# A change to a kernel

A Trainium2 kernel in raw Bass. Each change is traced through the code before it is run; then its result is given, and at the end why.

## The inputs

From the reference program:

~~~python
kernel_name = 'mk_gnn_preln_d2_gnn_r32_62fa8a'
~~~

The reference program's inputs, by name, type and shape:

~~~text
x: float32 [1250, 128]
src: int32 [20000]
dst: int32 [20000]
edge_attr_4: float32 [20000, 4]
L0_gnn_W: float32 [128, 128]
L0_gnn_b_W: float32 [128]
L0_gnn_a_src: float32 [128]
L0_gnn_a_dst: float32 [128]
L0_gnn_a_b: float32 [1]
L0_gnn_res_W: float32 [128, 128]
L0_gnn_res_b: float32 [128]
L0_gnn_Wi: float32 [384, 128]
L0_gnn_Wh_g: float32 [384, 128]
L0_gnn_bi: float32 [384]
L0_gnn_bh: float32 [384]
L1_gnn_W_edge: float32 [4, 128, 128]
L1_gnn_b_edge: float32 [4, 128]
L1_gnn_W_ih: float32 [384, 128]
L1_gnn_W_hh: float32 [384, 128]
L1_gnn_b_ih: float32 [384]
L1_gnn_b_hh: float32 [384]
~~~

## The kernel

This version passes the check below. Parts that the changes do not touch are left out, as marked.

~~~python
from contextlib import ExitStack
from collections import namedtuple
import numpy as np
import concourse.bass as bass
from concourse import mybir
ALU = mybir.AluOpType
ACT = mybir.ActivationFunctionType
AX = mybir.AxisListType
F32 = mybir.dt.float32
F16 = mybir.dt.float16
BF16 = mybir.dt.bfloat16
F8 = mybir.dt.float8e4
I32 = mybir.dt.int32
U16 = mybir.dt.uint16
P = 128
N = 1250
E = 20000
TYPES = 4
STEPS = 4
NT = -(-N // P)
NP = NT * P
LAST = N - (NT - 1) * P
ET = -(-E // P)
EFULL = E // P
EREST = E - EFULL * P
GROUP = 4
RING = 2 * GROUP
SLOW = 5
LANE_PART = 20
WIN = 64
SUB = WIN // 2
NW = NP // WIN
NS = NP // SUB
ETP = -(-ET // GROUP) * GROUP
assert ETP % LANE_PART == 0 and ETP % SLOW == 0
SLOTS = NW * ETP
CELLS = NT * WIN
HALF = CELLS // 2
CH = 256
NCH = NP // CH
BASE = 16
ROOM = 22627.0
UNIT = 512.0
LOW_NIBBLES = 0x0F0F
READY = 8
NG = (NCH + 1) // 2
SLOPE = 0.2
CEIL = 1e30
EPS = 1e-5
FAR = 1e30
LOWEST = -1e20
PAD_DST = 1 << 13
W_GAT, W_RES, W_GI, W_GH, W_IH, W_HH, W_EDGE, NWT = 0, 1, 2, 5, 8, 11, 14, 18
B_W, A_SRC, A_DST, B_RES, B_GI, B_GH, B_IH, B_HH, B_EDGE, NB = 0, 1, 2, 3, 4, 7, 10, 13, 16, 20
def build(nc, x, src, dst, attr, W, b_W, a_src, a_dst, a_b, res_W, res_b, Wi, Wh_g, bi, bh,
          W_edge, b_edge, W_ih, W_hh, b_ih, b_hh, out):
    with ExitStack() as ctx:
        def sb(name, shape, dt):
            return ctx.enter_context(nc.sbuf_tensor(name, shape, dt))
        def ps(name, shape, dt=F32):
            return ctx.enter_context(nc.psum_tensor(name, shape, dt))
        def sem(name):
            return ctx.enter_context(nc.semaphore(name))
        def sems(tag, names):
            return namedtuple("Semaphores", names)(*(sem(tag + n) for n in names.split()))
# ... lines 66 to 68 left out
        iota = sb("iota", [P, CELLS], F16)
# ... lines 70 to 82 left out
        def carve(shape, dt, size):
            lo, n = used[0], size * int(np.prod(shape))
            used[0] += n
            assert used[0] <= 2 * ETP * P
            v = store[:, lo // 2:(lo + n) // 2]
            if dt != BF16:
                v = v.bitcast(dt)
            names = "abcd"[:len(shape)]
            return v.rearrange(f"p ({' '.join(names)}) -> p {' '.join(names)}",
                               **dict(zip(names[1:], shape[1:]))) if len(shape) > 1 else v
# ... lines 93 to 117 left out
        half_hot = cell_hot[:].rearrange("p u c -> p (u c)")[:, 0:RING * HALF].rearrange("p (u c) -> p u c", u=RING)
# ... lines 119 to 123 left out
        count_sum = sb("count_sum", [P, NT], F32)
        excess = sb("excess", [P, NT * P], BF16)
# ... lines 126 to 136 left out
        absent = sb("absent", [P, NT * P], F32)
# ... lines 138 to 155 left out
        hn = sb("hn", [P, NT, P], F32)
        hT = sb("hT", [P, NP], F32)
        probT = sb("probT", [P, NP], F32)
# ... lines 159 to 161 left out
        proj = sb("proj", [P, 4], F32)
        dst_bias = sb("dst_bias", [P, 1], F32)
        Wh = sb("Wh", [P, NT, P + 1], F32)
        attn = sb("attn", [P, NT, P], F32)
        biasT = probT
        h1 = sb("h1", [P, NP], F32)
        edge_rows = sb("edge_rows", [P, TYPES * P], F32)
        edge_sq = sb("edge_sq", [P, TYPES], F32)
        edge_b = sb("edge_b", [P, TYPES], F32)
        edge_q = sb("edge_q", [P, 4], F32)
        edge_up = sb("edge_up", [P, 1], F32)
        edge_down = sb("edge_down", [P, 2], F32)
        squares = attn[:, 0:TYPES]
# ... lines 175 to 197 left out
        big = ps("big", [P, 4, 512])
        small = ps("small", [P, 4, 512])
        psA, psB, psC, psD = (small[:, q] for q in range(4))
        smallf = small[:].rearrange("p b c -> p (b c)")
        bigf = big[:].rearrange("p b c -> p (b c)")
        L = sems("ld_", "attr src dst x w0 w1 w2 w3 w4 w5 w6 bias ab out")
        C = sems("c_", "iota pads const ident ident16 free lane_no")
        S0 = sems("s0_", "chain lane_rows lanes_T lanes16 rows ranks ranks_T best best_T table fields_T fields b_diag "
                  "w_T w_sb bias_sb hn stats var rstd norm lanes "
                  "h_T h_sb b_cols proj_ps proj folded Wh_ps Wh s_ps s_rows s_flat s_dst s_lift")
        E1 = sems("e_", "sq link bound scale bias wide w_T w_sb spread rows_ps rows")
        K = sems("k_", "cellw taken pair slot window evac digits countT absent counted excess rowmax logit "
                 "lmax shift bent exps probs probT probsb agg denom recip attn")
        G = sems("g_", "a_ps aS gates rz z uu vv n dd ee h turn")
        T = sems("t_", "ps full hi lo")
        X = sems("x_", "ps sum stats mv var rstd norm hn hT_ps hT")
        F = sems("f_", "ps out")
        V = sems("v_", "total total_ps verdict general")
        Z = sems("z_", "start weights cells slot pair window counts sums kept biased zero nodes nodes_sb taken")
        block = ctx.enter_context(nc.Block())
        def fwin(f):
            return f.rearrange("p (i d) -> p i d", i=NT)
        def there(n):
            return not isinstance(n, int) or 0 <= n < NT
        def later(n, k=1):
            return not isinstance(n, int) or n >= k
        def edge_tiles(eng, j, ahead):
            word = eng.value_load(table[0:1, j:j + 1], min_val=0, max_val=65536 * (ETP + 1))
            first, second, tiles = eng.snap(word & 255), eng.snap((word >> 8) & 255), eng.snap(word >> 16)
            total = eng.alloc_register()
            eng.reg_mov(total, ahead + 2 * tiles)
            return (first, second, tiles, ahead), eng.snap(total, min_val=0, max_val=4 * NS * ETP)
        def sub_tile(first, k):
            return nc.s_assert_within(first + k, 0, ETP - GROUP, skip_runtime_bounds_check_because=
                                      "first is a tile of edges, and the groups from it on end within ETP")
        def slow_tile(s, J, t):
            return NT + (s * NT + J) * TYPES + t
        def slow_edges(n, half, k, u):
            return (n * 2 + half) * ETP + k * SLOW + u
        def cell_banks(layer, k):
            pair = k % 2 if layer == 1 else (0, 0, 0, 1, 0)[k]
            return ((big[:, 2], big[:, 3]), (psB, psC))[pair]
        def width(layer, c):
            return min(CH, N - c * CH) if layer == 1 else CH
        def gather_bank(s, c):
            return (psD, psA)[(NG * s + c // 2) % 2][:, c % 2 * CH:c % 2 * CH + width(1, c)]
        def nodes_bank(c):
            return big[:, c, 0:CH] if c < 2 else psA[:, 0:CH]
# ... lines 246 to 292 left out
            def norm_scale():
                pool.wait_ge(S0.var, 1)
                g.tensor_tensor(rstd[:], var_e[:], power[:], ALU.pow).then_inc(S0.rstd, 1)
# ... lines 296 to 314 left out
            def chunk_scale(y, c):
                i = slice(2 * c, 2 * c + 2)
                pool.wait_ge(X.var, y + 1)
                g.tensor_tensor(rstd[:, i], var_e[:, i], power[:, i], ALU.pow).then_inc(X.rstd, 1)
            def slow_cells(n, J):
                pool.wait_ge(Z.window, 2 * n + 1)
                for half in range(2):
                    last = g.tensor_tensor(cell_w[:, half], fields[:, 2],
                                           base_w[:, bass.ds(2 * J + half, 1)].to_broadcast([P, ETP]), ALU.subtract)
                last.then_inc(Z.cells, 1)
# ... lines 325 to 338 left out
        def _(act):
# ... lines 340 to 360 left out
            def layernorm_relu(tiles):
                for i in tiles:
                    last = a.activation(hn[:, i], xn[:, i], ACT.Relu, bias=nmr[:, i:i + 1],
                                        scale=rstd[:, i:i + 1])
                return last
            def evac(J, half):
                act.wait_ge(K.window, 2 * J + half + 1)
                if J > 0:
                    act.wait_ge(K.digits, J)
                o = packed.rearrange("p (i d) -> p i d", i=NT)[:, :, half * WIN:(half + 1) * WIN]
                a.copy(o.rearrange("p i (b d) -> p b i d", b=2),
                       big[:, 2 * half:2 * half + 2, 0:HALF].rearrange("p b (i d) -> p b i d", d=SUB)
                       ).then_inc(K.evac, 1)
            def absences(n):
                act.wait_ge(K.countT, n + 1)
                if later(n):
                    act.wait_ge(K.exps, n)
                a.activation(absent[:], smallf[:, 0:NP], ACT.Relu, bias=far[:, 0:1], scale=-FAR).then_inc(K.absent, 1)
            def counts_out(n, total=None):
                if later(n):
                    act.wait_ge(K.probs, n)
                a.activation(count[:], smallf[:, 0:NP], ACT.Copy, accum_out=total).then_inc(K.counted, 1)
            def excesses(n):
                act.wait_ge(K.counted, n + 1)
                if n > 0:
                    act.wait_ge(K.excess, n)
                a.activation(excess[:], count[:], ACT.Relu, bias=few[:, 0:1],
                             accum_out=excess_sum[:, n:n + 1]).then_inc(K.excess, 1)
            def exponentials(n):
                act.wait_ge(K.bent, n + 1)
                act.wait_ge(K.shift, n + 1)
                if later(n):
                    act.wait_ge(K.probT, n)
                a.activation(exp_a[:], bent[:], ACT.Exp, bias=shift_col[:, 0:1]).then_inc(K.exps, 1)
            def probs_out(n):
                act.wait_ge(K.probT, n + 1)
                if later(n):
                    act.wait_ge(K.agg, n)
                a.copy(probT[:], smallf[:, 0:NP]).then_inc(K.probsb, 1)
            def attn_out(n, J):
                act.wait_ge(K.recip, n + 1)
                a.activation(attn[:, bass.ds(J, 1)].rearrange("p a d -> p (a d)"), psD[:, 0:P], ACT.Copy,
                             scale=denom_r[:, 0:1]).then_inc(K.attn, 1)
            def turn(J):
                if there(J - 1):
                    evac(J - 1, 1)
                if there(J - 3):
                    probs_out(J - 3)
                if there(J - 4):
                    attn_out(J - 4, J - 4)
                if there(J - 2):
                    exponentials(J - 2)
                if there(J):
                    evac(J, 0)
                if there(J - 1):
                    absences(J - 1)
                    counts_out(J - 1, count_sum[:, J - 1:J])
                    excesses(J - 1)
            act.wait_ge(S0.w_T, 1)
            a.copy(w_gat[:, 0:P], psA[:, 0:P])
            a.copy(wT[:, W_RES], psA[:, P:2 * P]).then_inc(S0.w_sb, 1)
            a.copy(bcol[:], psA[:, 2 * P:2 * P + NB]).then_inc(S0.bias_sb, 1)
            act.wait_ge(C.const, 5)
            act.wait_ge(S0.bias_sb, 1)
# ... lines 425 to 427 left out
            act.wait_ge(S0.proj_ps, 1)
            a.copy(proj[:], psA[:, 0:4]).then_inc(S0.proj, 1)
            act.wait_ge(S0.proj, 1)
            act.wait_ge(L.ab, 16)
# ... lines 432 to 434 left out
            for k in range(3):
                act.wait_ge(S0.w_T, 2 + k)
                a.copy(wT[:, 2 + 4 * k:6 + 4 * k], big[:, k].rearrange("p (m o) -> p m o", o=P)).then_inc(S0.w_sb, 1)
            act.wait_ge(S0.norm, 1)
            layernorm_relu(range(NT)).then_inc(S0.hn, 1)
            act.wait_ge(S0.h_T, 1)
            a.copy(hT[:], smallf[:, 0:NP]).then_inc(S0.h_sb, 1)
            act.wait_ge(S0.Wh_ps, 1)
            act.wait_ge(S0.folded, 1)
            tiles3 = small[:, 0:3, 0:3 * (P + 1)].rearrange("p b (i o) -> p b i o", o=P + 1)
            a.copy(Wh[:, 0:9, 0:P].rearrange("p (b i) o -> p b i o", b=3), tiles3[:, :, :, 0:P])
            a.copy(Wh[:, 9, 0:P], psD[:, 0:P]).then_inc(S0.Wh, 1)
            a.activation(s_dst[:, 0:9].rearrange("p (b i) -> p b i", b=3), tiles3[:, :, :, P], ACT.Identity,
                         bias=dst_bias[:, 0:1])
# ... lines 449 to 473 left out
            def attention_in(g, c):
                act.wait_ge(G.a_ps, g + 1)
                if g >= 2:
                    act.wait_ge(G.gates, g - 1)
                a.activation(aS[:, g % 2], big[:, c % 2, 0:CH], ACT.Identity,
                             bias=bcol[:, B_RES:B_RES + 1]).then_inc(G.aS, 1)
            def cell_gates(layer, g, q, k, w, first=False):
                bank_rz, bank_n = cell_banks(layer, k)
                act.wait_ge(G.gates, g + 1)
                if not first:
                    act.wait_ge(G.ee, g - 1)
                a.activation(rz[:, q, 0, 0:w], bank_rz[:, 0:w], ACT.Tanh, bias=gb[:, layer, 0:1], scale=0.5)
                a.activation(hnb[:, q, 0:w], bank_n[:, CH:CH + w], ACT.Identity, bias=gb[:, layer, 3:4],
                             scale=0.5).then_inc(G.rz, 1)
                a.activation(rz[:, q, 1, 0:w], bank_rz[:, CH:CH + w], ACT.Tanh, bias=gb[:, layer, 1:2],
                             scale=0.5).then_inc(G.z, 1)
            def cell_new(g, q, w, first=False):
                act.wait_ge(G.vv, g + 1)
                if not first:
                    act.wait_ge(G.h, g - 1)
                a.activation(nn[:, q, 0:w], vv[:, q, 0:w], ACT.Tanh).then_inc(G.n, 1)
            def first_gates(c):
                cell_gates(0, c, c % 2, c, CH, c < 2)
            def first_new(c):
                cell_new(c, c % 2, CH, c < 2)
            def second_norm(y, c):
                act.wait_ge(X.norm, y + 1)
                for i in (2 * c, 2 * c + 1):
                    last = a.activation(hn[:, i], x1[:, i], ACT.Relu, bias=nmr[:, i:i + 1], scale=rstd[:, i:i + 1])
                last.then_inc(X.hn, 1)
            def second_h(y, c):
                act.wait_ge(X.hT_ps, y + 1)
                a.copy(h1[:, c * CH:(c + 1) * CH], big[:, c % 2, 0:CH]).then_inc(X.hT, 1)
            def split_hi(s, i):
                act.wait_ge(T.full, NT * s + i + 1)
                a.copy(m16[s % 2][:, i, 0], full[:, i % 2]).then_inc(T.hi, 1)
            evac(NT - 1, 1)
            probs_out(NT - 3)
# ... lines 512 to 557 left out
            def slow_counts(n):
                act.wait_ge(Z.window, 2 * n + 3)
                o = count32.rearrange("p (i d) -> p i d", i=NT)
                for half in range(2):
                    last = a.copy(o[:, :, half * WIN:(half + 1) * WIN].rearrange("p i (b d) -> p b i d", b=2),
                                  big[:, 2 * half:2 * half + 2, 0:HALF].rearrange("p b (i d) -> p b i d", d=SUB))
                last.then_inc(Z.counts, 1)
            def step(s):
                for c in range(NCH):
                    g = NCH * (s + 1) + c
                    cell_gates(1, g, g % 2, g, width(1, c))
                    cell_new(g, g % 2, width(1, c))
                    if s < STEPS - 1:
                        for i in ((), (0, 1, 2, 3), (), (4, 5, 6, 7), (8, 9))[c]:
                            split_hi(s + 1, i)
# ... lines 573 to 610 left out
        def _(dve):
            v = nc.vector
            n = [0]
            def link(ins):
                n[0] += 1
                ins.then_inc(S0.chain, 1)
                dve.wait_ge(S0.chain, n[0])
# ... lines 618 to 661 left out
            def edge_scales():
                dve.wait_ge(E1.bound, 1)
                up, down = edge_up[:].bitcast(I32), edge_down[:, 0:1].bitcast(I32)
                link(v.tensor_scalar(edge_up[:], edge_q[:, 3:4], ROOM, None, ALU.mult))
                link(v.tensor_scalar(up, up, 23, 23, ALU.logical_shift_right, ALU.logical_shift_left))
                v.tensor_scalar(down, up, -1.0, float(263 << 23), ALU.mult, ALU.add).then_inc(E1.scale, 1)
            def window_cells(j, half):
                if j >= 2:
                    dve.wait_ge(K.pair, ends[j - 2])
                v.tensor_scalar(cell_w[:, half], fields[:, 2], -float(CELLS * j), None, ALU.add).then_inc(K.cellw, 1)
            dve.wait_ge(S0.stats, 1)
            v.tensor_scalar(var_e[:], mv[:, :, 1], EPS, None, ALU.add).then_inc(S0.var, 1)
            dve.wait_ge(S0.best_T, 1)
            dve.wait_ge(C.const, 5)
            up, down = (psB[0:1, q * NS:(q + 1) * NS].rearrange("p (w b) -> p w b", b=2) for q in range(2))
# ... lines 677 to 686 left out
            link(v.scalar_tensor_tensor(rg_n[:, 2], begin[:, :, 1], 256.0, begin[:, :, 0], ALU.mult, ALU.add))
            v.scalar_tensor_tensor(table[:], tiles_of, 65536.0, rg_n[:, 2], ALU.mult, ALU.add).then_inc(S0.table, 1)
            dve.wait_ge(S0.fields, 2)
            window_cells(0, 0)
# ... lines 691 to 700 left out
            def gate_biases():
                dve.wait_ge(S0.bias_sb, 1)
                for l, (gi, gh) in enumerate(((B_GI, B_GH), (B_IH, B_HH))):
                    link(v.tensor_tensor(gb[:, l, 0:2], bcol[:, gi:gi + 2], bcol[:, gh:gh + 2], ALU.add))
                    v.tensor_scalar(gb[:, l, 0:2], gb[:, l, 0:2], 0.5, None, ALU.mult)
                    v.tensor_copy(gb[:, l, 2:3], bcol[:, gi + 2:gi + 3])
                    link(v.tensor_scalar(gb[:, l, 3:4], bcol[:, gh + 2:gh + 3], 0.5, None, ALU.mult))
            def one_hots(j, half, tiles_of):
                first, second, tiles, ahead = tiles_of
                dve.wait_ge(K.cellw, j + 1)
                dve.sem_inc(K.taken, 1)
                with dve.Fori(0, tiles, GROUP) as k:
                    before = dve.snap(ahead + 2 * k)
                    for b, begin in enumerate((first, second)):
                        tile = sub_tile(begin, k)
                        for u in range(0, GROUP, 2):
                            dve.wait_ge(K.slot, before + b * GROUP + u + 2)
                            for q in (u, u + 1):
                                last = v.tensor_scalar(half_hot[:, b * GROUP + q], iota[:, b * HALF:(b + 1) * HALF],
                                                       cell_w[:, half, bass.ds(tile + q, 1)],
                                                       fields[:, 1, bass.ds(tile + q, 1)],
                                                       ALU.is_equal, ALU.mult)
                            last.then_inc(K.pair, 2)
            def read_digits(n):
                dve.wait_ge(K.evac, 2 * n + 2)
                pk = packed.rearrange("p (i d) -> p i d", i=NT)
                v.tensor_scalar(nibbles[:, 0, :, n * P:(n + 1) * P], pk, LOW_NIBBLES, None, ALU.bitwise_and)
                v.tensor_scalar(nibbles[:, 1, :, n * P:(n + 1) * P], pk, 4, LOW_NIBBLES,
                                ALU.logical_shift_right, ALU.bitwise_and).then_inc(K.digits, 1)
            def row_max(n, J):
                dve.wait_ge(K.absent, n + 1)
                if not isinstance(n, int):
                    dve.sem_inc(Z.taken, 1)
                v.tensor_tensor_reduce(masked[:], s_rows[:], absent[:], 1.0, LOWEST, ALU.subtract, ALU.max,
                                       top_col[:, 0:1]).then_inc(K.rowmax, 1)
                dve.wait_ge(K.rowmax, n + 1)
                sd = s_dst[:, bass.ds(J, 1)]
                v.scalar_tensor_tensor(bent[:], masked[:], s_lift[:, bass.ds(J, 1)], s_flat[:], ALU.add,
                                       ALU.max).then_inc(K.bent, 1)
                v.scalar_tensor_tensor(logit_col[:], top_col[:], s_low[:, 0:1], sd, ALU.max, ALU.add).then_inc(K.logit, 1)
                dve.wait_ge(K.logit, n + 1)
                v.scalar_tensor_tensor(lmax_col[:], logit_col[:], SLOPE, logit_col[:], ALU.mult,
                                       ALU.max).then_inc(K.lmax, 1)
                dve.wait_ge(K.lmax, n + 1)
                if later(n):
                    dve.wait_ge(K.exps, n)
                v.scalar_tensor_tensor(shift_col[:], sd, SLOPE, lmax_col[:], ALU.mult,
                                       ALU.subtract).then_inc(K.shift, 1)
            def weigh(n):
                dve.wait_ge(K.exps, n + 1)
                dve.wait_ge(K.counted, n + 1)
                v.scalar_tensor_tensor(exp_a[:], exp_a[:], CEIL, count[:], ALU.min, ALU.mult).then_inc(K.probs, 1)
            def reciprocals(n):
                dve.wait_ge(K.agg, n + 1)
                v.tensor_scalar(denom[:], psD[:, P:P + 1], 1e-30, None, ALU.max).then_inc(K.denom, 1)
                dve.wait_ge(K.denom, n + 1)
                if later(n):
                    dve.wait_ge(K.attn, n)
                v.reciprocal(denom_r[:], denom[:]).then_inc(K.recip, 1)
            def next_range(j):
                if j < NW:
                    ranges[j], ends[j] = edge_tiles(dve, j, ends[j - 1])
            def turn(J):
                if there(J):
                    one_hots(2 * J, 0, ranges[2 * J])
                if there(J - 1):
                    read_digits(J - 1)
                if there(J + 1):
                    window_cells(2 * J + 2, 0)
                if there(J - 2):
                    weigh(J - 2)
                next_range(2 * J + 1)
                next_range(2 * J + 2)
                if there(J):
                    one_hots(2 * J + 1, 1, ranges[2 * J + 1])
                if there(J - 1):
                    row_max(J - 1, J - 1)
                if there(J + 1):
                    window_cells(2 * J + 3, 1)
                if there(J - 3):
                    reciprocals(J - 3)
            dve.wait_ge(S0.table, 1)
            ranges, ends = {}, {-1: 0}
            next_range(0)
            for J in range(NT):
                turn(J)
                if J == 0:
                    gate_biases()
                    dve.wait_ge(S0.s_dst, 1)
# ... lines 790 to 795 left out
            def totals():
                dve.wait_ge(K.counted, NT)
                dve.wait_ge(K.excess, NT)
                v.tensor_reduce(total[:, 0:1], count_sum[:], AX.X, ALU.add)
                v.tensor_reduce(total[:, 1:2], excess_sum[:], AX.X, ALU.add).then_inc(V.total, 1)
            def verdicts():
                dve.wait_ge(V.total_ps, 1)
                v.tensor_scalar(verdict[:, 0:1], psA[0:1, 0:1], float(E), None, ALU.not_equal)
                v.tensor_scalar(verdict[:, 1:2], psA[0:1, 1:2], 0.0, None, ALU.is_gt).then_inc(V.verdict, 1)
                dve.wait_ge(V.verdict, 1)
                v.tensor_tensor(general[:], verdict[:, 0:1], verdict[:, 1:2], ALU.max).then_inc(V.general, 1)
            def cell_front(layer, g, q, k, w, first=False):
                dve.wait_ge(G.rz, g + 1)
                if later(g):
                    dve.wait_ge(G.vv, g)
                v.scalar_tensor_tensor(uu[:, 0:w], rz[:, q, 0, 0:w], 1.0, hnb[:, q, 0:w], ALU.add,
                                       ALU.mult).then_inc(G.uu, 1)
                dve.wait_ge(G.uu, g + 1)
                if not first:
                    dve.wait_ge(G.n, g - 1)
                v.scalar_tensor_tensor(vv[:, q, 0:w], cell_banks(layer, k)[1][:, 0:w], gb[:, layer, 2:3], uu[:, 0:w],
                                       ALU.add, ALU.add).then_inc(G.vv, 1)
            def cell_back(layer, c, g, q, w):
                h = (hT, h1)[layer]
                cs = slice(c * CH, c * CH + w)
                dve.wait_ge(G.n, g + 1)
                v.tensor_tensor(dd[:, 0:w], h[:, cs], nn[:, q, 0:w], ALU.subtract).then_inc(G.dd, 1)
                dve.wait_ge(G.dd, g + 1)
                dve.wait_ge(G.z, g + 1)
                v.scalar_tensor_tensor(ee[:, 0:w], rz[:, q, 1, 0:w], 1.0, dd[:, 0:w], ALU.add,
                                       ALU.mult).then_inc(G.ee, 1)
                dve.wait_ge(G.ee, g + 1)
                v.scalar_tensor_tensor(h1[:, cs], ee[:, 0:w], 0.5, nn[:, q, 0:w], ALU.mult,
                                       ALU.add).then_inc(G.h, 1)
            def first_front(c):
                cell_front(0, c, c % 2, c, CH, c < 2)
            def first_back(c):
                cell_back(0, c, c, c % 2, CH)
            def layer_sum(y, c):
                i = slice(2 * c, 2 * c + 2)
                dve.wait_ge(X.ps, y + 1)
                v.tensor_tensor(x1[:, i], xn[:, i], nodes_bank(c).rearrange("p (i d) -> p i d", d=P),
                                ALU.add).then_inc(X.sum, 1)
                dve.wait_ge(X.sum, y + 1)
                for i in (2 * c, 2 * c + 1):
                    last = v.bn_stats(stats[:, i], x1[:, i])
                last.then_inc(X.stats, 1)
            def variances(y, c):
                dve.wait_ge(X.stats, y + 1)
                for i in (2 * c, 2 * c + 1):
                    last = v.bn_aggr(mv[:, i], stats[:, i])
                last.then_inc(X.mv, 1)
                dve.wait_ge(X.mv, y + 1)
                i = slice(2 * c, 2 * c + 2)
                v.tensor_scalar(var_e[:, i], mv[:, i, 1], EPS, None, ALU.add).then_inc(X.var, 1)
            def second_norm(y, c):
                i = slice(2 * c, 2 * c + 2)
                dve.wait_ge(X.rstd, y + 1)
                v.scalar_tensor_tensor(nmr[:, i], mv[:, i, 0], -1.0, rstd[:, i], ALU.mult, ALU.mult).then_inc(X.norm, 1)
            def features_in(s, i):
                n = NT * s + i
                dve.wait_ge(T.ps, n + 1)
                if n >= 2:
                    dve.wait_ge(T.lo, n - 1)
                v.tensor_tensor(full[:, i % 2], big[:, i % 2], edge_rows[:], ALU.add).then_inc(T.full, 1)
            def split_lo(s, i):
                dve.wait_ge(T.hi, NT * s + i + 1)
                v.tensor_tensor(m16[s % 2][:, i, 1], full[:, i % 2], m16[s % 2][:, i, 0],
                                ALU.subtract).then_inc(T.lo, 1)
            read_digits(NT - 1)
            weigh(NT - 2)
            first_front(0)
            row_max(NT - 1, NT - 1)
            reciprocals(NT - 3)
            first_back(0)
            totals()
            layer_sum(0, 0)
# ... lines 873 to 931 left out
            def outputs(c):
                dve.wait_ge(F.ps, c + 1)
                v.tensor_tensor(xn[:, 2 * c:2 * c + 2], x1[:, 2 * c:2 * c + 2],
                                big[:, c % 2, 0:CH].rearrange("p (i d) -> p i d", d=P), ALU.add).then_inc(F.out, 1)
            def messages_in(s, c, g):
                w = width(1, c)
                dve.wait_ge(G.a_ps, g + 1)
                dve.wait_ge(G.gates, g - 1)
                v.tensor_scalar(aS[:, g % 2, 0:w], gather_bank(s, c), edge_down[:, 0:1], None,
                                ALU.mult).then_inc(G.aS, 1)
            def step(s):
                g = NCH * (s + 1)
                def front(c):
                    cell_front(1, g + c, (g + c) % 2, g + c, width(1, c))
                def back(c):
                    cell_back(1, c, g + c, (g + c) % 2, width(1, c))
                def features(*tiles):
                    if s < STEPS - 1:
                        for i in tiles:
                            features_in(s + 1, i)
                def splits(*tiles):
                    if s < STEPS - 1:
                        for i in tiles:
                            split_lo(s + 1, i)
                def out_chunk(c):
                    if s == STEPS - 1:
                        outputs(c)
# ... lines 959 to 988 left out
            def slow_messages_in(c, g, q):
                dve.wait_ge(G.a_ps, g + 1)
                dve.wait_ge(G.gates, g - 1)
                v.scalar_tensor_tensor(aS[:, q], psA[:, 0:CH], edge_down[:, 1:2], biasT[:, c * CH:(c + 1) * CH],
                                       ALU.mult, ALU.add).then_inc(G.aS, 1)
# ... lines 994 to 1043 left out
        def _(pe):
# ... lines 1045 to 1064 left out
            def spans():
                for lo in range(0, NP, 512):
                    yield lo, min(NP, lo + 512)
# ... lines 1068 to 1082 left out
            mm(psA[:, 2:4], b_cols[:], bcol[:, A_SRC:A_DST + 1], start=True, stop=True,
               skip_group_check=True).then_inc(S0.proj_ps, 1)
            pe.wait_ge(S0.table, 1)
            pe.wait_ge(S0.fields, 2)
            pe.wait_ge(S0.proj, 1)
            pe.wait_ge(S0.hn, 1)
            for i in range(NT):
                last = t_.transpose(smallf[:, i * P:(i + 1) * P], hn[:, i], ident[:])
# ... lines 1091 to 1099 left out
            def score_rows():
                pe.wait_ge(S0.Wh, 1)
                pe.wait_ge(S0.s_dst, 1)
                for lo, hi in spans():
                    last = mm(smallf[:, lo:hi], a_rows[:], hT[:, lo:hi], start=True, stop=True)
                last.then_inc(S0.s_ps, 1)
            def window(j, half, tiles_of):
                if later(j, 2):
                    pe.wait_ge(K.evac, j - 1)
                for b in range(2):
                    mm(big[:, 2 * half + b, 0:2], zero16[:, 0:P], zero16[:, 0:2], start=True, stop=False,
                       skip_group_check=True)
                first, second, tiles, ahead = tiles_of
                with pe.Fori(0, tiles, GROUP) as k:
                    before = pe.snap(ahead + 2 * k)
                    for b, begin in enumerate((first, second)):
                        tile = sub_tile(begin, k)
                        for u in range(0, GROUP, 2):
                            pe.wait_ge(K.pair, before + b * GROUP + u + 2)
                            for q in (u, u + 1):
                                last = mm(big[:, 2 * half + b, 0:HALF],
                                          lane_hot[:, :, bass.ds(tile + q, 1)].rearrange("p l a -> p (l a)"),
                                          half_hot[:, b * GROUP + q], start=False, stop=False, skip_group_check=True)
                            last.then_inc(K.slot, 2)
                for b in range(2):
                    last = mm(big[:, 2 * half + b, 0:2], zero16[:, 0:P], zero16[:, 0:2], start=False, stop=True,
                              skip_group_check=True)
                last.then_inc(K.window, 1)
            def count_turn(n):
                pe.wait_ge(K.digits, n + 1)
                if n >= 2:
                    pe.wait_ge(K.probsb, n - 1)
                else:
                    pe.wait_ge(S0.s_rows, 1)
                for i in range(NT):
                    for q in range(TYPES):
                        last = mm(smallf[:, i * P:(i + 1) * P], A8[:, q // 2, i, n * P:(n + 1) * P, q % 2], ident16[:],
                                  start=(q == 0), stop=(q == TYPES - 1), skip_group_check=True)
                last.then_inc(K.countT, 1)
            def prob_turn(n, counted):
                pe.wait_ge(K.probs, n + 1)
                pe.wait_ge(K.absent, counted)
                pe.wait_ge(K.counted, counted)
                for i in range(NT):
                    last = t_.transpose(smallf[:, i * P:(i + 1) * P], exp_a[:, i * P:(i + 1) * P], ident[:])
                last.then_inc(K.probT, 1)
            def aggregate(n):
                pe.wait_ge(K.probsb, n + 1)
                if later(n):
                    pe.wait_ge(K.attn, n)
                for i in range(NT):
                    last = mm(psD[:, 0:P + 1], probT[:, i * P:(i + 1) * P], Wh[:, i], start=(i == 0),
                              stop=(i == NT - 1), skip_group_check=True)
                last.then_inc(K.agg, 1)
            def edge_weights():
                pe.wait_ge(E1.wide, 1)
                for t in range(TYPES):
                    last = t_.transpose(psD[:, t * P:(t + 1) * P], wn[:, W_EDGE + t], ident[:])
                last.then_inc(E1.w_T, 1)
            def edge_biases():
                pe.wait_ge(E1.w_sb, 1)
                pe.wait_ge(E1.spread, 1)
                mm(psD, ones[:], spread.rearrange("p t o -> p (t o)"), start=True, stop=True).then_inc(E1.rows_ps, 1)
            ahead = [0]
            def next_window(j, half):
                tiles_of, ahead[0] = edge_tiles(pe, j, ahead[0])
                window(j, half, tiles_of)
            def turn(J):
                if there(J):
                    next_window(2 * J, 0)
                if J == 0:
                    score_rows()
                if there(J - 1):
                    count_turn(J - 1)
                if there(J - 3):
                    aggregate(J - 3)
                if there(J):
                    next_window(2 * J + 1, 1)
                if there(J - 2):
                    prob_turn(J - 2, min(J, NT))
            pe.wait_ge(S0.lanes, 1)
            pe.wait_ge(C.ident16, 1)
            pe.wait_ge(S0.w_sb, 4)
            pe.sem_inc(K.slot, RING)
            for J in range(NT):
                turn(J)
                if J == 1:
                    edge_weights()
                if J == 2:
                    edge_biases()
                    pe.wait_ge(E1.rows, 1)
            def gates_h(layer, g, c, k):
                h = (hT, h1)[layer][:, c * CH:c * CH + width(layer, c)]
                wh, w = (W_GH, W_HH)[layer], width(layer, c)
                bank_rz, bank_n = cell_banks(layer, k)
                mm(bank_n[:, CH:CH + w], wT[:, wh + 2], h, start=True, stop=True, skip_group_check=True)
                mm(bank_rz[:, 0:w], wT[:, wh], h, start=True, stop=False, skip_group_check=True)
                mm(bank_rz[:, CH:CH + w], wT[:, wh + 1], h, start=False, stop=False, skip_group_check=True)
            def gates_x(layer, g, c, k, q):
                wx, w = (W_GI, W_IH)[layer], width(layer, c)
                bank_rz, bank_n = cell_banks(layer, k)
                a = aS[:, q, 0:w]
                pe.wait_ge(G.aS, g + 1)
                mm(bank_rz[:, 0:w], wT[:, wx], a, start=False, stop=True, skip_group_check=True)
                mm(bank_n[:, 0:w], wT[:, wx + 2], a, start=True, stop=True, skip_group_check=True)
                mm(bank_rz[:, CH:CH + w], wT[:, wx + 1], a, start=False, stop=True,
                   skip_group_check=True).then_inc(G.gates, 1)
            def cell_free(g):
                pe.wait_ge(G.vv, g + 1)
                pe.wait_ge(G.z, g + 1)
            def residual(c, attended):
                pe.wait_ge(K.attn, attended)
                mm(big[:, c % 2, 0:CH], wT[:, W_RES], hT[:, c * CH:(c + 1) * CH], start=True, stop=False,
                   skip_group_check=True)
                for i in range(2):
                    last = mm(big[:, c % 2, i * P:(i + 1) * P], attn[:, 2 * c + i], ident[:], start=False, stop=(i == 1),
                              skip_group_check=True)
                last.then_inc(G.a_ps, 1)
            def nodes_turn(g, c):
                pe.wait_ge(G.h, g + 1)
                for i in range(2):
                    last = t_.transpose(nodes_bank(c)[:, i * P:(i + 1) * P],
                                        h1[:, c * CH + i * P:c * CH + (i + 1) * P], ident[:])
                last.then_inc(X.ps, 1)
            def hidden_turn(y, c):
                pe.wait_ge(X.hn, y + 1)
                for i in range(2):
                    last = t_.transpose(big[:, c % 2, i * P:(i + 1) * P], hn[:, 2 * c + i], ident[:])
                last.then_inc(X.hT_ps, 1)
            def features(s, i):
                if s == 0:
                    pe.wait_ge(X.hT, i // 2 + 1)
                else:
                    pe.wait_ge(G.h, NCH * s + i // 2 + 1)
                    pe.wait_ge(T.full, NT * s + i - 1)
                mm(big[:, i % 2], h1[:, i * P:(i + 1) * P], wT[:, W_EDGE:NWT].rearrange("p t o -> p (t o)"),
                   start=True, stop=True).then_inc(T.ps, 1)
# ... lines 1237 to 1247 left out
                            last = mm(bank[:, 0:w], m16[s % 2][:, i, part, t * P:(t + 1) * P],
                                      A8[:, t % 2, i, lo:lo + w, t // 2],
                                      start=(i == 0 and part == 0 and t == 0),
                                      stop=(i == NT - 1 and part == 1 and t == TYPES - 1), skip_group_check=True)
                if tiles[-1] == NT - 1:
                    last.then_inc(G.a_ps, end - first)
            residual(0, 2)
            pe.wait_ge(K.evac, NW)
            gates_h(0, 0, 0, 0)
            count_turn(NT - 1)
            aggregate(NT - 3)
            gates_x(0, 0, 0, 0, 0)
            prob_turn(NT - 2, NT)
# ... lines 1261 to 1336 left out
            def slow_count_turn(n, J):
                pe.wait_ge(Z.counts, J + 2)
                pe.wait_ge(K.probsb, n)
                for i in range(NT):
                    last = t_.transpose(smallf[:, i * P:(i + 1) * P], count32[:, i * P:(i + 1) * P], ident[:])
                last.then_inc(K.countT, 1)
            def out_turn(c, g):
                pe.wait_ge(G.h, g + 1)
                for i in range(2):
                    last = t_.transpose(big[:, c % 2, i * P:(i + 1) * P],
                                        h1[:, c * CH + i * P:c * CH + (i + 1) * P], ident[:])
                last.then_inc(F.ps, 1)
# ... lines 1349 to 1351 left out
                def next_features(*tiles):
                    if more:
                        for i in tiles:
                            features(s + 1, i)
                def cells_h(c):
                    cell_free(g + c - 2)
                    gates_h(1, g + c, c, g + c)
                def cells_x(c):
                    gates_x(1, g + c, c, g + c, (g + c) % 2)
                def out_chunk(c):
                    if not more:
                        if c >= 2:
                            pe.wait_ge(F.out, c - 1)
                        out_turn(c, g + c)
# ... lines 1366 to 1473 left out
INPUTS = ["x", "src", "dst", "edge_attr_4", "L0_gnn_W", "L0_gnn_b_W", "L0_gnn_a_src", "L0_gnn_a_dst",
# ... lines 1475 to 1477 left out
def kernel(**inputs):
# ... lines 1479 to 1483 left out
    for name in INPUTS:
        a = np.ascontiguousarray(inputs[name])
        arrays["in_" + name] = a
        args.append(nc.dram_tensor("in_" + name, a.shape, mybir.dt.from_np(a.dtype), kind="ExternalInput").ap())
    o = nc.dram_tensor("out_0", (N, P), F32, kind="ExternalOutput").ap()
# ... lines 1489 to 1491 left out
~~~

## The check

Each version is built for the chip and then run in the instruction-level simulator with its race detector on. The run must end, and the outputs must be finite and agree with the reference within bounds. A version can fail by a data race, a semaphore race, a deadlock, NaN or inf, wrong values, a read of memory that it has not written, or a refusal by the build. The simulator fills memory that was never written with NaN and refuses most reads of bytes that still belong to an earlier tile.

## Change 1, to the kernel above

~~~diff
--- before.py
+++ after.py
@@ -165,6 +165,7 @@
         attn = sb("attn", [P, NT, P], F32)
         biasT = probT
         h1 = sb("h1", [P, NP], F32)
+        half_hots = (half_hot, h1[:].bitcast(BF16).rearrange("p (u c) -> p u c", u=RING))
         edge_rows = sb("edge_rows", [P, TYPES * P], F32)
         edge_sq = sb("edge_sq", [P, TYPES], F32)
         edge_b = sb("edge_b", [P, TYPES], F32)
@@ -206,7 +207,7 @@
                   "w_T w_sb bias_sb hn stats var rstd norm lanes "
                   "h_T h_sb b_cols proj_ps proj folded Wh_ps Wh s_ps s_rows s_flat s_dst s_lift")
         E1 = sems("e_", "sq link bound scale bias wide w_T w_sb spread rows_ps rows")
-        K = sems("k_", "cellw taken pair slot window evac digits countT absent counted excess rowmax logit "
+        K = sems("k_", "cellw taken pair_a pair_b slot_a slot_b window evac digits countT absent counted excess rowmax logit "
                  "lmax shift bent exps probs probT probsb agg denom recip attn")
         G = sems("g_", "a_ps aS gates rz z uu vv n dd ee h turn")
         T = sems("t_", "ps full hi lo")
@@ -219,6 +220,8 @@
             return f.rearrange("p (i d) -> p i d", i=NT)
         def there(n):
             return not isinstance(n, int) or 0 <= n < NT
+        def probs_place(n):
+            return hn[:].rearrange("p i d -> p (i d)") if isinstance(n, int) and n % 2 == 0 else probT[:]
         def later(n, k=1):
             return not isinstance(n, int) or n >= k
         def edge_tiles(eng, j, ahead):
@@ -394,9 +397,11 @@
                 a.activation(exp_a[:], bent[:], ACT.Exp, bias=shift_col[:, 0:1]).then_inc(K.exps, 1)
             def probs_out(n):
                 act.wait_ge(K.probT, n + 1)
-                if later(n):
+                if not isinstance(n, int):
                     act.wait_ge(K.agg, n)
-                a.copy(probT[:], smallf[:, 0:NP]).then_inc(K.probsb, 1)
+                elif n >= 2:
+                    act.wait_ge(K.agg, n - 1)
+                a.copy(probs_place(n), smallf[:, 0:NP]).then_inc(K.probsb, 1)
             def attn_out(n, J):
                 act.wait_ge(K.recip, n + 1)
                 a.activation(attn[:, bass.ds(J, 1)].rearrange("p a d -> p (a d)"), psD[:, 0:P], ACT.Copy,
@@ -406,15 +411,16 @@
                     evac(J - 1, 1)
                 if there(J - 3):
                     probs_out(J - 3)
+                if there(J - 2):
+                    exponentials(J - 2)
                 if there(J - 4):
                     attn_out(J - 4, J - 4)
-                if there(J - 2):
-                    exponentials(J - 2)
+                if there(J - 1):
+                    absences(J - 1)
+                    counts_out(J - 1, count_sum[:, J - 1:J])
                 if there(J):
                     evac(J, 0)
                 if there(J - 1):
-                    absences(J - 1)
-                    counts_out(J - 1, count_sum[:, J - 1:J])
                     excesses(J - 1)
             act.wait_ge(S0.w_T, 1)
             a.copy(w_gat[:, 0:P], psA[:, 0:P])
@@ -498,6 +504,7 @@
                 cell_new(c, c % 2, CH, c < 2)
             def second_norm(y, c):
                 act.wait_ge(X.norm, y + 1)
+                act.wait_ge(K.agg, NT - 1)
                 for i in (2 * c, 2 * c + 1):
                     last = a.activation(hn[:, i], x1[:, i], ACT.Relu, bias=nmr[:, i:i + 1], scale=rstd[:, i:i + 1])
                 last.then_inc(X.hn, 1)
@@ -667,7 +674,7 @@
                 v.tensor_scalar(down, up, -1.0, float(263 << 23), ALU.mult, ALU.add).then_inc(E1.scale, 1)
             def window_cells(j, half):
                 if j >= 2:
-                    dve.wait_ge(K.pair, ends[j - 2])
+                    dve.wait_ge((K.pair_a, K.pair_b)[half], ends[j - 2])
                 v.tensor_scalar(cell_w[:, half], fields[:, 2], -float(CELLS * j), None, ALU.add).then_inc(K.cellw, 1)
             dve.wait_ge(S0.stats, 1)
             v.tensor_scalar(var_e[:], mv[:, :, 1], EPS, None, ALU.add).then_inc(S0.var, 1)
@@ -707,6 +714,7 @@
                     link(v.tensor_scalar(gb[:, l, 3:4], bcol[:, gh + 2:gh + 3], 0.5, None, ALU.mult))
             def one_hots(j, half, tiles_of):
                 first, second, tiles, ahead = tiles_of
+                slot, pair = ((K.slot_a, K.pair_a), (K.slot_b, K.pair_b))[half]
                 dve.wait_ge(K.cellw, j + 1)
                 dve.sem_inc(K.taken, 1)
                 with dve.Fori(0, tiles, GROUP) as k:
@@ -714,13 +722,13 @@
                     for b, begin in enumerate((first, second)):
                         tile = sub_tile(begin, k)
                         for u in range(0, GROUP, 2):
-                            dve.wait_ge(K.slot, before + b * GROUP + u + 2)
+                            dve.wait_ge(slot, before + b * GROUP + u + 2)
                             for q in (u, u + 1):
-                                last = v.tensor_scalar(half_hot[:, b * GROUP + q], iota[:, b * HALF:(b + 1) * HALF],
+                                last = v.tensor_scalar(half_hots[half][:, b * GROUP + q], iota[:, b * HALF:(b + 1) * HALF],
                                                        cell_w[:, half, bass.ds(tile + q, 1)],
                                                        fields[:, 1, bass.ds(tile + q, 1)],
                                                        ALU.is_equal, ALU.mult)
-                            last.then_inc(K.pair, 2)
+                            last.then_inc(pair, 2)
             def read_digits(n):
                 dve.wait_ge(K.evac, 2 * n + 2)
                 pk = packed.rearrange("p (i d) -> p i d", i=NT)
@@ -759,28 +767,28 @@
                 v.reciprocal(denom_r[:], denom[:]).then_inc(K.recip, 1)
             def next_range(j):
                 if j < NW:
-                    ranges[j], ends[j] = edge_tiles(dve, j, ends[j - 1])
+                    ranges[j], ends[j] = edge_tiles(dve, j, ends[j - 2])
             def turn(J):
+                if there(J - 1):
+                    read_digits(J - 1)
                 if there(J):
                     one_hots(2 * J, 0, ranges[2 * J])
-                if there(J - 1):
-                    read_digits(J - 1)
                 if there(J + 1):
                     window_cells(2 * J + 2, 0)
+                if there(J - 4):
+                    reciprocals(J - 4)
                 if there(J - 2):
                     weigh(J - 2)
                 next_range(2 * J + 1)
                 next_range(2 * J + 2)
                 if there(J):
                     one_hots(2 * J + 1, 1, ranges[2 * J + 1])
+                if there(J + 1):
+                    window_cells(2 * J + 3, 1)
                 if there(J - 1):
                     row_max(J - 1, J - 1)
-                if there(J + 1):
-                    window_cells(2 * J + 3, 1)
-                if there(J - 3):
-                    reciprocals(J - 3)
             dve.wait_ge(S0.table, 1)
-            ranges, ends = {}, {-1: 0}
+            ranges, ends = {}, {-2: 0, -1: 0}
             next_range(0)
             for J in range(NT):
                 turn(J)
@@ -863,6 +871,7 @@
                 v.tensor_tensor(m16[s % 2][:, i, 1], full[:, i % 2], m16[s % 2][:, i, 0],
                                 ALU.subtract).then_inc(T.lo, 1)
             read_digits(NT - 1)
+            reciprocals(NT - 4)
             weigh(NT - 2)
             first_front(0)
             row_max(NT - 1, NT - 1)
@@ -1110,17 +1119,18 @@
                     mm(big[:, 2 * half + b, 0:2], zero16[:, 0:P], zero16[:, 0:2], start=True, stop=False,
                        skip_group_check=True)
                 first, second, tiles, ahead = tiles_of
+                slot, pair = ((K.slot_a, K.pair_a), (K.slot_b, K.pair_b))[half]
                 with pe.Fori(0, tiles, GROUP) as k:
                     before = pe.snap(ahead + 2 * k)
                     for b, begin in enumerate((first, second)):
                         tile = sub_tile(begin, k)
                         for u in range(0, GROUP, 2):
-                            pe.wait_ge(K.pair, before + b * GROUP + u + 2)
+                            pe.wait_ge(pair, before + b * GROUP + u + 2)
                             for q in (u, u + 1):
                                 last = mm(big[:, 2 * half + b, 0:HALF],
                                           lane_hot[:, :, bass.ds(tile + q, 1)].rearrange("p l a -> p (l a)"),
-                                          half_hot[:, b * GROUP + q], start=False, stop=False, skip_group_check=True)
-                            last.then_inc(K.slot, 2)
+                                          half_hots[half][:, b * GROUP + q], start=False, stop=False, skip_group_check=True)
+                            last.then_inc(slot, 2)
                 for b in range(2):
                     last = mm(big[:, 2 * half + b, 0:2], zero16[:, 0:P], zero16[:, 0:2], start=False, stop=True,
                               skip_group_check=True)
@@ -1148,7 +1158,7 @@
                 if later(n):
                     pe.wait_ge(K.attn, n)
                 for i in range(NT):
-                    last = mm(psD[:, 0:P + 1], probT[:, i * P:(i + 1) * P], Wh[:, i], start=(i == 0),
+                    last = mm(psD[:, 0:P + 1], probs_place(n)[:, i * P:(i + 1) * P], Wh[:, i], start=(i == 0),
                               stop=(i == NT - 1), skip_group_check=True)
                 last.then_inc(K.agg, 1)
             def edge_weights():
@@ -1160,27 +1170,28 @@
                 pe.wait_ge(E1.w_sb, 1)
                 pe.wait_ge(E1.spread, 1)
                 mm(psD, ones[:], spread.rearrange("p t o -> p (t o)"), start=True, stop=True).then_inc(E1.rows_ps, 1)
-            ahead = [0]
+            ahead = [0, 0]
             def next_window(j, half):
-                tiles_of, ahead[0] = edge_tiles(pe, j, ahead[0])
+                tiles_of, ahead[half] = edge_tiles(pe, j, ahead[half])
                 window(j, half, tiles_of)
             def turn(J):
+                if there(J - 1):
+                    count_turn(J - 1)
                 if there(J):
                     next_window(2 * J, 0)
                 if J == 0:
                     score_rows()
-                if there(J - 1):
-                    count_turn(J - 1)
-                if there(J - 3):
-                    aggregate(J - 3)
                 if there(J):
                     next_window(2 * J + 1, 1)
                 if there(J - 2):
                     prob_turn(J - 2, min(J, NT))
+                if there(J - 3):
+                    aggregate(J - 3)
             pe.wait_ge(S0.lanes, 1)
             pe.wait_ge(C.ident16, 1)
             pe.wait_ge(S0.w_sb, 4)
-            pe.sem_inc(K.slot, RING)
+            pe.sem_inc(K.slot_a, RING)
+            pe.sem_inc(K.slot_b, RING)
             for J in range(NT):
                 turn(J)
                 if J == 1:
@@ -1251,6 +1262,7 @@
                                       stop=(i == NT - 1 and part == 1 and t == TYPES - 1), skip_group_check=True)
                 if tiles[-1] == NT - 1:
                     last.then_inc(G.a_ps, end - first)
+            pe.wait_ge(K.evac, NW - 1)
             residual(0, 2)
             pe.wait_ge(K.evac, NW)
             gates_h(0, 0, 0, 0)
~~~

### Trace

1. The diff, hunk by hunk.
 - `half_hots`: adds a second one-hot ring, a BF16 view of `h1`.
 - Semaphores: `pair`/`slot` become `pair_a`/`pair_b`/`slot_a`/`slot_b`.
 - `probs_place`: even integer n uses `hn`, all other n use `probT`.
 - `probs_out`: waits on `K.agg` at n-1 from n = 2.
 - Act `turn`: `exponentials` moves before `attn_out`; `absences` and `counts_out` move before `evac(J, 0)`.
 - `second_norm`: new wait `K.agg >= NT - 1`.
 - `window_cells`, `one_hots`, `window`: per-half semaphores and ring.
 - `next_range` and `ahead`: accumulate per half.
 - DVE `turn`: `read_digits` first, `reciprocals(J - 4)`, `row_max` last; the tail adds `reciprocals(NT - 4)`.
 - `aggregate`: reads `probs_place(n)`.
 - PE `turn`: `count_turn` first, `aggregate` last; two slot seeds; wait `K.evac >= NW - 1` before `residual(0, 2)`.

2. Shape of the new ring. NP = 1280, CELLS = 640, HALF = 320, RING = 8. `h1` is 1280 × 4 = 5120 B per partition, or 2560 BF16; 8 × 320 = 2560. The view fits exactly and adds no space. One-hot values are powers of 16, as exact in BF16 as needed. SBUF operands on VectorE and PE are legal.

3. Is a one-hot slot rewritten before its matmul has read it? Each trip adds 2 four times to `pair`, 8 per GROUP of 4, which is `2 * tiles` per window. For half 0, window 0, trip 0: `before` = 0, `slot_a` = 8, and the waits are 2, 4, 6, 8; all pass. Trip 1: waits 10, 12, 14, 16, each needing two matmuls that freed the same slots. Window 2 starts at `ends[0]`, and `slot_a` stands at 8 plus all consumed in window 0. PE uses `ahead[half]`, DVE `ends[j - 2]`: the same sums. The seed `{-2: 0, -1: 0}` serves j = 0 and 1. Window 19 continues from `ends[17]`. The two sides agree.

4. Does `window_cells` wait on the right count? `window_cells(2J+2, 0)` reads `ends[2J]`, set by `next_range(2J)` in turn J-1, or by the initial call for J = 0. `window_cells(2J+3, 1)` reads `ends[2J+1]`, set earlier in the same turn. Both have matching parity. `K.cellw` still rises in window order.

5. Does `h1` hold anything else during the loop? The printed writers are `cell_back` and `second_h`. The first, `first_back(0)`, waits `G.n >= 1`, behind `G.gates`, whose matmuls follow window 19 on PE. The Trainium skill states that matmuls complete in program order, so the ring reads are over. Aliases in the left-out lines cannot be judged.

6. Probability buffers. `probs_out(0)` writes `hn`; it waits `K.probT`, set by a PE transpose queued after the prologue transposes that read `hn`. `probs_out(2)` waits `K.agg >= 1`, so `aggregate(0)` has read `hn`. `probs_out(3)` waits 2, covering `aggregate(1)` on `probT`. `probs_out(8)` waits 7, covering `aggregate(6)`. `aggregate(n)` waits `K.probsb >= n + 1`. Register-valued n keeps `probT` and the old wait.

7. `second_norm` overwrites `hn`. The last even reader is `aggregate(8)`, which makes `K.agg` 9 = NT - 1. The bytes are covered. Could the wait deadlock? It needs `aggregate(8)` ahead of `hidden_turn(0, 0)` on PE, and `probs_out(8)` and `attn_out(7)` ahead of `second_norm` on Act. Those calls lie in left-out tail lines, so this stays unsettled there, with no failure in the printed lines.

8. Does the new order of a middle turn, J = 5, deadlock?
 - PE `count_turn(4)` needs `digits >= 5` and `probsb >= 3`. DVE reads digits first, after `evac(4, 1)`, Act's first action; `probs_out(2)` is its second and needs `prob_turn(2)` from PE turn 4.
 - PE window 10 needs `evac >= 9`, done in turn 4. DVE `one_hots(10)` runs with it.
 - Act `exponentials(3)` needs `bent` and `shift` 4, from `row_max(3)` in DVE turn 4, and `probT >= 3`, done.
 - Act `attn_out(1)` needs `recip >= 2`: DVE `reciprocals(1)`, after `one_hots(10)`, needs `aggregate(1)` from PE turn 4.
 - Act `absences(4)` needs `count_turn(4)`; `counts_out(4)` needs `probs >= 4`, DVE `weigh(3)`, which waits on `exponentials(3)`, earlier on Act.
 - PE window 11 needs `evac >= 10`. `prob_turn(3)` needs `absent` and `counted` 5. `aggregate(2)` needs `probsb >= 3` and `attn >= 2`.
 Every wait points to work that precedes it; no cycle.

9. Small turns. J = 1: `count_turn(0)` overwrites `smallf` after `S0.s_rows`, as its wait says; `score_rows` ran in PE turn 0. J = 2: `count_turn(1)` has no `probsb` wait. Is `counts_out(0)` finished? `K.digits >= 2` needs `evac(1, 1)`, queued on Act after `counts_out(0)`; the Trainium skill gives ScalarE a strict FIFO queue. `edge_biases` uses psD after turn 2 and waits `E1.rows`; `aggregate(0)` first writes psD in turn 3. No overlap.

10. PSUM reuse of `smallf`. `prob_turn(J-2)` waits `absent` and `counted` at J, so both Act reads of the count are over. The next `count_turn(J)` waits `probsb >= J - 1`, so `probs_out(J-2)` has read. psD: `aggregate(n)` waits `attn >= n`, and `attn_out` waits on `recip`, which follows the DVE read of the denominator. Bank sharing is ordered throughout.

11. Tail. `residual(0, 2)` writes big bank 0. `evac(9, 0)` is Act's 19th evacuation, and NW - 1 = 19, so the new wait covers it; the NW wait then guards banks 2 and 3. `evac(9, 0)` does not depend on the residual. `reciprocals(6)` needs `aggregate(6)`, at the end of PE turn 9, which needs `probs_out(6)` and `attn_out(5)`; both are in Act turn 9. The DVE tail issues it before `weigh(8)`, so Act may place `attn_out(6)` before or after `exponentials(8)`. The old sequence of `reciprocals` calls is kept, with none missing or doubled: 5 in turn 9, 6, then 7.

12. `packed`: `evac(J, 0)` waits `digits >= J`, now met at the start of DVE turn J. `evac(J-1, 1)` needs `digits >= J - 1`, met one turn before. `count` is read by `excesses` and `weigh` before the next `counts_out`, which waits on `K.probs`: that covers `weigh`, and through `weigh`'s wait on `K.exps`, raised by an `exponentials` that Act issues after that `excesses`, it covers `excesses` too.

13. Weighing. No printed line gives a fault; rings, counts, order and buffers close. The riskiest new access is the rewrite of `hn` in `second_norm`, closed by `act.wait_ge(K.agg, NT - 1)`; the residual risk is a hang in the unseen tail order, or an unseen alias of `h1` or `hn`. The forecast is a pass.

Verdict before the run: it passes the check (chance of passing: 80 in 100).

### Result

The version passed the check. It also gave the right result on a Trainium2 chip.

## Why change 1 passed

A near version failed with a data race:

~~~text
PsumBankConflict: PSUM bank conflict (core 0): PE WRITE(big) and the earlier Activation READ(big) both use PSUM bank 0, partitions 0-31, and nothing orders them: the earlier instruction is Activation instruction #125 and engine PE is only synchronized with Activation instructions through #124.
Prior Instruction I-488 : ACT TensorCopy wait:S[k_digits]>=9 out=[dt.uint16@digit_words_set:[[2560, 128], [32, 2], [128, 10], [1, 32]]] in=[dt.float32@big_set:[[2048, 128], [512, 2], [1, 320]]]  update:S[k_evac]++1
[cut]
~~~

From that version to this one:

~~~diff
--- before.py
+++ after.py
@@ -1263,4 +1263,5 @@
                 if tiles[-1] == NT - 1:
                     last.then_inc(G.a_ps, end - first)
+            pe.wait_ge(K.evac, NW - 1)
             residual(0, 2)
             pe.wait_ge(K.evac, NW)
~~~

The place most easily broken is PSUM bank 0 of `big` at the end of the unrolled loop. `residual(0, 2)` writes `big[:, 0, 0:CH]`, while `evac(9, 0)` on Act reads banks 0 and 1 of `big`.

In the earlier passing kernel, Act ran `evac(J, 0)` before `absences(J - 1)` and `counts_out(J - 1)`. The wait `pe.wait_ge(K.counted, counted)` in `prob_turn(7, 9)` therefore also covered `evac(9, 0)`. Change 1 puts `evac(J, 0)` after `counts_out`, so that cover is gone. `K.attn` at 2 does not replace it.

`pe.wait_ge(K.evac, NW - 1)` does. NW is 20, and `evac(9, 0)` is the 19th increment of `K.evac`: after `evac(0, 0)`, each Act turn adds `evac(J - 1, 1)` and then `evac(J, 0)`.

The near version lacks only this line. Its message names a PE write of `big` bank 0 against Act's I-488, which waits `k_digits>=9` and reads two banks. That is `evac(9, 0)`. PE was synchronized only through Act instruction #124, one short of #125; #124 is likely `counts_out(8)`.

The deciding rule is in the message and the Trainium skill's PSUM page: two engines on one bank and quadrant must be ordered, reads included.

The trace in hindsight. Step 11 decided it: it counts `evac(9, 0)` as Act's 19th evacuation, matches that to NW - 1, and names bank 0. It does not say that moving `evac(J, 0)` behind `counts_out` removed the former cover, and the last step ranks the `hn` rewrite as riskier, which the near run does not bear out.

Step 7 left the tail order open, and step 11's placing of `attn_out(6)` around `exponentials(8)` rested on left-out Act lines. Step 2's claim about exact BF16 values and step 5's doubt about aliases of `h1` also depend on left-out lines. The pass settles the hang and the value doubts for this run.

To carry over. When an evacuation is moved behind instructions whose semaphore another engine already waits on, check whether that wait had also covered the evacuation, and count the increments of any explicit wait put before the bank's next write.
